# A change to a kernel

A Trainium2 kernel in raw Bass. Each change is traced through the code before it is run; then its result is given, and at the end why.

## The inputs

From the reference program:

~~~python
kernel_name = 'mk_metaformer_d1_conv_nchw256_r2_008c9d'
~~~

The reference program's inputs, by name, type and shape:

~~~text
x: float32 [4, 128, 32, 32]
L0_conv_qkv_cmp_w: float32 [128, 384]
L0_conv_qkv_cmp_b: float32 [384]
L0_conv_qkv_slc_w: float32 [128, 384]
L0_conv_qkv_slc_b: float32 [384]
L0_conv_cmpk_w1: float32 [2048, 256]
L0_conv_cmpk_b1: float32 [256]
L0_conv_cmpk_w2: float32 [256, 128]
L0_conv_cmpk_b2: float32 [128]
L0_conv_cmpv_w1: float32 [2048, 256]
L0_conv_cmpv_b1: float32 [256]
L0_conv_cmpv_w2: float32 [256, 128]
L0_conv_cmpv_b2: float32 [128]
L0_conv_pos_embed: float32 [1, 16, 128]
L0_conv_win_qkv_w: float32 [128, 384]
L0_conv_win_qkv_b: float32 [384]
L0_conv_win_proj_w: float32 [128, 128]
L0_conv_win_proj_b: float32 [128]
L0_conv_win_bias_table: float32 [169, 4]
L0_conv_proj_cmp_w: float32 [128, 128]
L0_conv_proj_cmp_b: float32 [128]
L0_conv_proj_slc_w: float32 [128, 128]
L0_conv_proj_slc_b: float32 [128]
L0_conv_gate_w1: float32 [128, 32]
L0_conv_gate_b1: float32 [32]
L0_conv_gate_w2: float32 [32, 3]
L0_conv_gate_b2: float32 [3]
L0_ffn_Wr: float32 [128, 8]
L0_ffn_br: float32 [8]
L0_ffn_ln_g: float32 [8, 128]
L0_ffn_ln_b: float32 [8, 128]
L0_ffn_W1: float32 [8, 128, 512]
L0_ffn_b1: float32 [8, 512]
L0_ffn_W2: float32 [8, 512, 128]
L0_ffn_b2: float32 [8, 128]
~~~

## The kernel

This version passes the check below. Parts that the changes do not touch are left out, as marked.

~~~python
import concourse.bass as bass
from concourse import mybir
from contextlib import ExitStack
F32 = mybir.dt.float32
U32 = mybir.dt.uint32
ALU = mybir.AluOpType
ACT = mybir.ActivationFunctionType
AX = mybir.AxisListType
B, C, H, W = 4, 128, 32, 32
N = H * W
NT = N // 128
HEADS, HD = 4, 32
SCALE = HD ** -0.5
KS = 4
NPOS = KS * KS
NBH = (H - KS) // 2 + 1
NB = NBH * NBH
M0, M1 = 128, NB - 128
NSEL = 16
NBLK = (H // KS) * (W // KS)
WS = 7
GRID = 5
WTOK = WS * WS
GH = C // 4
SIDE = 2 * WS - 1
NWIN = GRID * GRID
NPAIR = (NWIN + 1) // 2
NGRP = (NPAIR + 1) // 2
E, HF = 8, 512
HC = HF // 128
EPS_C, EPS_T = 1e-6, 1e-5
T_LAG = 2
NRING = T_LAG + 1
PSLOT = 6
O_LAG = 6
PW_LAG, OW_LAG = 2, 3
W_EARLY = 3
SEL_SP = 8
TOP_STEP = 3
SEL_STEP = NGRP-1
WPARTS = [(0, 10), (10, 10), (20, 5)]
ROW = C + 2
CAP = B * N + 128
NTILE = 2 * B * N // 128 + E
AHEAD = 2
NTAB = NTILE + 4
NPAD = NTAB - 2 * B * N // 128
ZROWS = 2 * B * N + (E + NPAD) * 128
O_B1, O_G, O_LB = HF, HF + HC, HF + HC + 1
W1X = HF + HC + 2
WPK = W1X + HC * C
TSTEP = 32
COLS = ["bq_c", "bk_c", "bv_c", "bq_s", "bk_s", "bv_s", "bq_w", "bk_w", "b1k0", "b1k1", "b1v0", "b1v1",
        "b2k", "gate_b1", "gate_b2", "br", "m0", "m1", "j", "j128"]
COL = {n: i for i, n in enumerate(COLS)}
COL_POS = len(COLS)
COL_DEST = COL_POS + NPOS
NCOL = COL_DEST + 2 * NT
ROW_BVW, ROW_B2V, ROW_PROJ, ROW_IOTA, ROW_BASE, ROW_STEP = 0, 128, 256, 640, 648, 656
NROW = ROW_STEP + TSTEP
def psum_plan(attention, tail, head):
    plan, uses, at = {}, [0] * 8, [0]
    def fill(*names, when=True, pair=False):
        if not when:
            return
        if pair and at[0] % 2:
            at[0] += 1
        for name in names:
            bank = at[0] % 8
            plan[name] = (bank, uses[bank])
            uses[bank] += 1
            at[0] += 1
    for s in "cs" if attention else "":
        for t in range(NT + T_LAG):
            if t < NT:
                fill(f"S{s}{t}a", f"S{s}{t}b", pair=True)
            if t >= NT and s == "c":
                fill(f"SW{t - NT}")
            if t == NT and s == "s":
                fill("xt0", "xt1", when=head)
            if t >= T_LAG:
                fill(f"T{s}{t - T_LAG}a", f"T{s}{t - T_LAG}b")
            if t == O_LAG:
                fill(f"O{s}0")
        if s == "c":
            fill("SW2", "qs0", "qs1", "imp", "Oc1")
            for g in range(PW_LAG, NGRP + OW_LAG):
                if W_EARLY <= g < NGRP:
                    fill(f"SW{g}")
                if 0 <= g - PW_LAG < NGRP:
                    fill(*(f"PW{p}" for p in pairs_of(g - PW_LAG)))
                if 0 <= g - OW_LAG < NGRP:
                    fill(f"OW{g - OW_LAG}")
                if g == SEL_STEP:
                    fill("ks", "vs")
            fill("vt")
    fill("xt0", "xt1", when=head and not attention)
    fill("Os1", *(f"pj{t}" for t in range(6)), when=tail)
    fill("xh0", "xh1", when=head)
    fill("pj6", "pj7", when=tail)
    fill("kc0", "kc1", "vc0", "vc1", "qc0", "qc1", "gh0", "gh1", "kw0", "kw1", "kw2", "qw0", "qw1", "qw2",
         "gz0", "gz1", "mk0", "mk1", "gt", when=head)
    fill("tt0", "tt1", when=tail)
    fill("mv0", when=head)
    fill("rl0", "rl1", when=tail)
    fill("vw0", "vw1", when=head)
    fill("rt", when=tail)
    fill(*(f"vw{g}" for g in range(2, NGRP)), "mv1", "k2", "v2", when=head)
    fill("rk", when=tail)
    return plan, uses
class Phase:
    def __init__(self, planned, base, turn=0):
        self.plan, self.uses = planned
        self.base, self.turn = base, turn
    def before(self, bank):
        return self.base[bank] + self.turn * self.uses[bank]
def pairs_of(g):
    return [p for p in (2 * g, 2 * g + 1) if p < NPAIR]
def pair_rows(p):
    return 64 * (len(windows_of(p)) - 1) + WTOK
def group_shape(g):
    return HEADS * len(pairs_of(g)), pair_rows(2 * g)
def windows_of(p):
    return [w for w in (2 * p, 2 * p + 1) if w < NWIN]
def build(nc, x, wqkv_c, wqkv_s, wqkv_w, w1k, w1v, w2k, w2v, gate_w1, gate_w2, projs, wr, fw1, fw2, fb1,
# ... lines 126 to 128 left out
    LINKS_FIRST, LINKS_MIDDLE = 7, 67
    def opening():
        return Phase(first, [0] * 8)
    def middle_one(b):
        return Phase(middle, first[1], b)
    def closing():
        return Phase(last_one, [first[1][k] + (B - 1) * middle[1][k] for k in range(8)])
    with ExitStack() as ctx:
        def sb(name, shape, dt=F32):
            return ctx.enter_context(nc.sbuf_tensor(name, shape, dt))
        def sem(name):
            return ctx.enter_context(nc.semaphore(name))
# ... lines 141 to 152 left out
        before = sb("before", [128, 128])
# ... lines 154 to 159 left out
        def col(name, p0=0, p1=128):
            return cols[p0:p1, COL[name]:COL[name] + 1]
# ... lines 162 to 185 left out
        v_sb = sb("v_sb", [128, 2, C])
# ... lines 187 to 191 left out
        R = sb("R", [128, 6192])
        PT = R[:, 0:2 * HEADS * PSLOT * 128].rearrange("p (a h n) -> p a h n", a=2, h=HEADS)
        pay = sb("pay", [128, 2, NT, ROW])
        at = [0]
        def part(n):
            at[0] += n
            return R[:, at[0] - n:at[0]]
        WIN = 2 * HEADS * WTOK
# ... lines 200 to 206 left out
        vselT = part(NSEL * NPOS)
# ... lines 208 to 242 left out
        Z = sb("Z", [128, NRING, HEADS])
# ... lines 244 to 267 left out
        ps = ctx.enter_context(nc.psum_tensor("ps", [128, 8 * 512], F32))
# ... lines 269 to 283 left out
        kbd_sel_ready, vselT_ready = sem("kbd_sel_ready"), sem("vselT_ready")
# ... lines 285 to 301 left out
        def bank(ph, name):
            k = ph.plan[name][0]
            return ps[:, 512 * k:512 * k + 512]
        def free_for(ph, name):
            k, n = ph.plan[name]
            return bank_read[k], ph.before(k) + n + 1
        def filled(ph, name):
            k, n = ph.plan[name]
            return bank_full[k], ph.before(k) + n + 1
        def copied(ph, name):
            k, n = ph.plan[name]
            return bank_read[k], ph.before(k) + n + 2
        def full_sem(ph, name):
            return bank_full[ph.plan[name][0]]
        def read_sem(ph, name):
            return bank_read[ph.plan[name][0]]
        def window(w):
            r, c = divmod(w, GRID)
            return WS * r, min(WS, H - WS * r), WS * c, min(WS, W - WS * c)
        def keys_to_blocks(eng, ops, ph, i):
            w0, nw = WPARTS[i]
            name = f"kw{i}"
            eng.wait_ge(zeroed, 7)
            eng.wait_ge(*filled(ph, name))
            for h in range(HEADS):
                p0, p1 = HD * h, HD * h + HD
                dst = kbdw[p0:p1, h, w0 * WTOK:(w0 + nw) * WTOK]
                src = bank(ph, name)[p0:p1, 0:nw * WTOK]
                if ops is nc.scalar:
                    last = ops.activation(dst, src, ACT.Identity, bias=col("bk_w", p0, p1))
                else:
                    last = ops.tensor_scalar(dst, src, col("bk_w", p0, p1), None, ALU.add)
            last.then_inc(read_sem(ph, name), 1)
        def hid(r):
            return ps[:, 512 * (2 + r % 2):512 * (2 + r % 2) + 512]
        def turned(r):
            return ps[:, 512 * (r % 2):512 * (r % 2) + C]
        def outputs(r):
            return ps[:, 512 * (4 + r % 2):512 * (4 + r % 2) + C]
# ... lines 341 to 367 left out
            def select_tokens(b):
                sp.wait_ge(xblk_ready, b + 1)
                sp.wait_ge(sel_ready, b + 1)
                sp.nop(nofuse=True)
                for i in range(SEL_SP):
                    idx = sp.value_load(topc[0:1, i:i + 1], min_val=0, max_val=NBLK - 1)
                    sp.dma_start(xg[:, i, :], xblk[:, bass.ds(idx, 1), :].rearrange("p a s -> p (a s)")).then_inc(xg_in, 16)
            def store_t(b):
                sp.wait_ge(t_ready, b + 1)
                sp.dma_start(t_d[bass.ds(b, 1), :, :].rearrange("a p n -> (a p) n") if not isinstance(b, int) else t_d[b, :, :],
                             r_P[:, 0:N]).then_inc(t_stored, 16)
# ... lines 379 to 400 left out
            def load_rows(i, k):
                row = sp.value_load(tab_i[0:1, 1, bass.ds(4 * i + k, 1)],
                                    min_val=0, max_val=E * CAP + (NPAD - 1) * 128)
                sp.dma_start(xrow[:, k, :], xs_d[bass.ds(row, 128), :]).then_inc(xrow_in[k], 16)
# ... lines 405 to 424 left out
        def _(pool):
# ... lines 426 to 438 left out
            def inverse_root(k):
                pool.wait_ge(var_ready, k + 1)
                gp.tensor_tensor(rstd[:, :], vpe[:, :], minus_half[:, :], ALU.pow).then_inc(rstd_ready, 1)
            def head(ph, b, norm):
                inverse_root(norm)
                pool.wait_ge(*copied(ph, "xh0"))
                pool.wait_ge(*copied(ph, "xh1"))
                pool.nop(nofuse=True)
                for wr in range(GRID):
                    nr = min(WS, H - WS * wr)
# ... lines 449 to 459 left out
            def windows(b):
                for g in range(NGRP + 1):
                    if g < NGRP:
                        n, np_ = group_shape(g)
                        pool.wait_ge(wmax_ready, b * NGRP + g + 1)
                        v = tw[g % 3][0:np_, 0:n * WTOK].rearrange("p (a m) -> p a m", m=WTOK)
                        gp.tensor_tensor(v, v, nmw[0:np_, g % 3, 0:n].unsqueeze(2).to_broadcast([np_, n, WTOK]),
                                         ALU.add).then_inc(wsub_ready, 1)
                    if g >= 1:
                        n, np_ = group_shape(g - 1)
                        k = (g - 1) % 3
                        pool.wait_ge(wrz_ready, b * NGRP + g)
                        v = ew[k][0:np_, 0:n * WTOK].rearrange("p (a m) -> p a m", m=WTOK)
                        gp.tensor_tensor(v, v, rZw[0:np_, k, 0:n].unsqueeze(2).to_broadcast([np_, n, WTOK]),
                                         ALU.mult).then_inc(wprob_ready, 1)
                    if g in (4, 5):
                        pool.wait_ge(sel_ready, b + 1)
                        pool.nop(nofuse=True)
                        n = (NSEL - SEL_SP) // 2
                        for i in range(SEL_SP + n * (g - 4), SEL_SP + n * (g - 3)):
                            idx = pool.value_load(topc[0:1, i:i + 1], min_val=0, max_val=NBLK - 1)
                            last = gp.tensor_copy(xg[:, i, :], xblk[:, bass.ds(idx, 1), :].rearrange("p a s -> p (a s)"))
                        last.then_inc(xg_ready, 1)
            def scatter_rows(b):
                for k in range(2):
                    pool.wait_ge(pay2_ready if k else pay_ready, b + 1)
                    pool.nop(nofuse=True)
                    for t in range(NT):
                        gp.indirect_dma_start(xs_d, bass.IndirectOffsetOnAxis(pos[:, NT * k + t:NT * k + t + 1], 0),
                                              pay[:, k, t, :], None).then_inc(scattered, 16)
            head(opening(), 0, 0)
            with pool.Fori(0, B - 1) as b:
# ... lines 492 to 496 left out
                pool.wait_ge(scattered, 16 * 2 * NT * (b + 1))
                pool.nop(nofuse=True)
                gp.memset(token[:, :], 0.0).then_inc(place_free, 1)
            windows(B - 1)
# ... lines 501 to 503 left out
            def weight_and_place(i, n):
                k, turn = n % 4, i + n // 4
                pool.wait_ge(xrow_in[k], 16 * turn + 16)
                if not isinstance(turn, int) or turn > 0:
                    pool.wait_ge(y_out[k], 16 * turn)
                pool.nop(nofuse=True)
                gp.tensor_copy(wd[:, k, :], xrow[:, k, C:C + 2]).then_inc(wd_ready, 1)
            def outputs_out(i):
                for r in range(4):
                    weight_and_place(i, r + 1)
                    pool.wait_ge(wd_ready, 4 * i + r + 1)
                    pool.wait_ge(y_ready, 4 * i + r + 3)
                    pool.nop(nofuse=True)
                    gp.indirect_dma_start(z_d, bass.IndirectOffsetOnAxis(wd[:, r, 1:2].bitcast(U32), 0),
                                          yrow[:, r, :], None).then_inc(y_out[r], 16)
# ... lines 519 to 523 left out
        def _(act):
            sc = nc.scalar
            def hidden_units(ph, name, a):
                h, bias = {"mk": (hk, "b1k"), "mv": (hv, "b1v")}[name]
                act.wait_ge(*filled(ph, f"{name}{a}"))
                sc.activation(h[:, a, :], bank(ph, f"{name}{a}")[:, 0:NB], ACT.Gelu,
                              bias=col(f"{bias}{a}")).then_inc(read_sem(ph, f"{name}{a}"), 1)
            def attention(ph, b):
                def exps(s, base, t, m):
                    act.wait_ge(max_ready, b * 2 * NT + base + t + 1)
                    for h in range(HEADS):
                        name = f"S{s}{t}{'ab'[h // 2]}"
                        last = sc.activation(Pb[t % NRING][:, h, 0:m], bank(ph, name)[:, (h % 2) * m:(h % 2) * m + m], ACT.Exp,
                                             bias=nmx[:, t % NRING, h:h + 1], accum_out=Z[:, t % NRING, h:h + 1])
                        if h % 2:
                            last.then_inc(read_sem(ph, name), 1)
                def second_chunk(s, t, m1):
                    name = f"T{s}{t}b"
                    act.wait_ge(*filled(ph, name))
                    dst = PT[0:m1, 1, :, 128 * (t % PSLOT):128 * (t % PSLOT) + 128]
                    src = bank(ph, name)[0:m1, :].rearrange("p (h n) -> p h n", h=HEADS)
                    if s == "c":
                        sc.activation(dst, src, ACT.Copy, accum_out=impacc[0:m1, 1, t:t + 1]).then_inc(read_sem(ph, name), 1)
                    else:
                        sc.activation(dst, src, ACT.Copy).then_inc(read_sem(ph, name), 1)
                act.wait_ge(t_stored, 16 * b + 16)
                for t in range(NT + T_LAG):
                    if t < NT:
                        exps("c", 0, t, NB)
                    if t >= T_LAG:
                        second_chunk("c", t - T_LAG, M1)
                for g in range(NGRP + OW_LAG):
                    if g < NGRP:
                        n, np_ = group_shape(g)
                        act.wait_ge(wsub_ready, b * NGRP + g + 1)
                        sc.activation(ew[g % 3][0:np_, 0:n * WTOK], tw[g % 3][0:np_, 0:n * WTOK], ACT.Exp)\
                          .then_inc(wexp_ready, 1)
                    if 0 <= g - PW_LAG < NGRP:
                        for p in pairs_of(g - PW_LAG):
                            np_ = pair_rows(p)
                            act.wait_ge(*filled(ph, f"PW{p}"))
                            sc.activation(ptw[0:WTOK, p % 4, :, 0:np_],
                                          bank(ph, f"PW{p}")[0:WTOK, :].rearrange("p (h n) -> p h n", h=HEADS)[:, :, 0:np_],
                                          ACT.Copy).then_inc(read_sem(ph, f"PW{p}"), 1)
                act.wait_ge(*filled(ph, "vt"))
                sc.activation(v_sb[:, :, :].rearrange("p a c -> p (a c)"), bank(ph, "vt")[:, 0:2 * C],
                              ACT.Copy).then_inc(read_sem(ph, "vt"), 1)
                for t in range(NT + T_LAG):
                    if t < NT:
                        exps("s", NT, t, 256)
                    if t >= T_LAG:
                        second_chunk("s", t - T_LAG, 128)
            def seam(ph, t, h):
                if t is not None:
                    sc.activation(x_res, x_tok[:, :, :], ACT.Copy).then_inc(xres_ready, 1)
                    act.wait_ge(xres_ready, t + 1)
                if h is not None:
                    for i in range(2):
                        act.wait_ge(*filled(ph, f"xt{i}"))
                        sc.activation(x_tok[:, 4 * i:4 * i + 4, :].rearrange("p t c -> p (t c)"), bank(ph, f"xt{i}"),
                                      ACT.Copy).then_inc(read_sem(ph, f"xt{i}"), 1)
                    for i in range(2):
                        act.wait_ge(*filled(ph, f"xh{i}"))
                        sc.activation(xhatT[:, 16 * i:16 * i + 16, :].rearrange("p r c -> p (r c)"), bank(ph, f"xh{i}"),
                                      ACT.Copy).then_inc(read_sem(ph, f"xh{i}"), 1)
                    for i in range(2):
                        act.wait_ge(*filled(ph, f"kc{i}"))
                        sc.activation(kcT[:, 16 * i:16 * i + 16, :].rearrange("p r c -> p (r c)"), bank(ph, f"kc{i}"),
                                      ACT.Identity, bias=col("bk_c")).then_inc(read_sem(ph, f"kc{i}"), 1)
                    for i in range(2):
                        act.wait_ge(*filled(ph, f"gh{i}"))
                        sc.activation(gh[:, 512 * i:512 * i + 512], bank(ph, f"gh{i}"), ACT.Gelu,
                                      bias=col("gate_b1")).then_inc(read_sem(ph, f"gh{i}"), 1)
                    keys_to_blocks(act, sc, ph, 1)
                    keys_to_blocks(act, sc, ph, 2)
                    for i in (0, 2):
                        w0, nw = WPARTS[i]
                        act.wait_ge(*filled(ph, f"qw{i}"))
                        sc.activation(qwT[:, w0 * WTOK:(w0 + nw) * WTOK], bank(ph, f"qw{i}")[:, 0:nw * WTOK],
                                      ACT.Identity, bias=col("bq_w")).then_inc(read_sem(ph, f"qw{i}"), 1)
                    for i in range(2):
                        act.wait_ge(*filled(ph, f"gz{i}"))
                        sc.activation(gz[0:3, 512 * i:512 * i + 512], bank(ph, f"gz{i}")[0:3, :], ACT.Identity,
                                      bias=col("gate_b2", 0, 3)).then_inc(read_sem(ph, f"gz{i}"), 1)
                    for a in range(2):
                        hidden_units(ph, "mk", a)
                    act.wait_ge(*filled(ph, "gt"))
                    sc.activation(ge[:, :, :].rearrange("p t g -> p (t g)"), bank(ph, "gt")[:, 0:3 * NT], ACT.Exp,
                                  scale=-1.0).then_inc(read_sem(ph, "gt"), 1)
                if t is not None:
                    for i in range(2):
                        act.wait_ge(*filled(ph, f"tt{i}"))
                        sc.activation(xtT[:, 512 * i:512 * i + 512], bank(ph, f"tt{i}"), ACT.Copy)\
                          .then_inc(read_sem(ph, f"tt{i}"), 1)
                if h is not None:
                    hidden_units(ph, "mv", 0)
                if t is not None:
                    for i in range(2):
                        act.wait_ge(*filled(ph, f"rl{i}"))
                        sc.activation(gr[0:E, 512 * i:512 * i + 512], bank(ph, f"rl{i}")[0:E, :], ACT.Identity,
                                      bias=col("br", 0, E)).then_inc(read_sem(ph, f"rl{i}"), 1)
                if t is not None:
                    act.wait_ge(xn_ready, 2 * t + 2)
                    sc.activation(pay[:, 1, :, 0:C], pay[:, 0, :, 0:C], ACT.Copy).then_inc(pay2_ready, 1)
                    act.wait_ge(ldif_ready, t + 1)
                    sc.activation(ldif[:, 1, :], ldif[:, 0, :], ACT.Exp).then_inc(lexp_ready, 1)
                if h is not None:
                    hidden_units(ph, "mv", 1)
# ... lines 632 to 644 left out
            def expert_weights(i, n):
                e = act.value_load(tab_i[0:1, 0, bass.ds(4 * i + n, 1)], min_val=0, max_val=E - 1)
                sc.activation(wx[:, n % 4, :], fw_sb[:, bass.ds(e, 1), 0:W1X].rearrange("p a n -> p (a n)"), ACT.Copy)\
                  .then_inc(wx_ready, 1)
            def hidden(r, n):
                act.wait_ge(h_full, n)
                for c in range(HC):
                    last = sc.activation(hT[:, r % 2, c, :], hid(r)[:, C * c:C * c + C], ACT.Gelu,
                                         bias=wx[:, r, O_B1 + c:O_B1 + c + 1])
                last.then_inc(h_ready, 1)
# ... lines 655 to 674 left out
        def _(dve):
# ... lines 676 to 684 left out
            def link(ins):
                links[1] += 1
                ins.then_inc(dve_done, 1)
                dve.wait_ge(dve_done, links[0] + links[1])
            def normalise(k, src, dst, eps, ready, started=None):
# ... lines 690 to 700 left out
                for t in range(NT):
                    last = ve.tensor_scalar(dst[:, t, :], src[:, t, :], mv[:, t, 0:1], rstd[:, t:t + 1],
                                            ALU.subtract, ALU.mult)
                    if t % 4 == 3:
                        last.then_inc(ready, 1)
            def queries(ph, name, bias):
                for i in range(2):
                    dve.wait_ge(*filled(ph, f"{name}{i}"))
                    ve.tensor_scalar(qT[:, 512 * i:512 * i + 512], bank(ph, f"{name}{i}"), col(bias), SCALE,
                                     ALU.add, ALU.mult).then_inc(read_sem(ph, f"{name}{i}"), 1)
            def branch_output(ph, s, i, dst):
                dve.wait_ge(*filled(ph, f"O{s}{i}"))
                ve.tensor_copy(dst[:, 512 * i:512 * i + 512], bank(ph, f"O{s}{i}")).then_inc(read_sem(ph, f"O{s}{i}"), 1)
            def attention(ph, b):
                def maxima(s, t, m):
                    dve.wait_ge(*filled(ph, f"S{s}{t}a"))
                    dve.wait_ge(*filled(ph, f"S{s}{t}b"))
                    k = ph.plan[f"S{s}{t}a"][0]
                    v = ps[:, 512 * k:512 * k + 1024].rearrange("p (a n) -> p a n", a=2)[:, :, 0:2 * m]
                    ve.tensor_reduce(nmx[:, t % NRING, :].rearrange("p (a h) -> p a h", a=2),
                                     v.rearrange("p a (h m) -> p a h m", h=2), AX.X, ALU.max, negate=True)\
                      .then_inc(max_ready, 1)
                def divide(s, t, m):
                    dve.wait_ge(*copied(ph, f"S{s}{t}b"))
                    link(ve.reciprocal(rZ[:, t % NRING, :], Z[:, t % NRING, :]))
                    for h in range(HEADS):
                        v = Pb[t % NRING][:, h, 0:m]
                        last = ve.tensor_scalar(v, v, rZ[:, t % NRING, h:h + 1],
                                                None, ALU.mult)
                    last.then_inc(prob_ready, 1)
                def first_chunk(s, t):
                    name = f"T{s}{t}a"
                    dve.wait_ge(*filled(ph, name))
                    dst = PT[:, 0, :, 128 * (t % PSLOT):128 * (t % PSLOT) + 128]
                    src = bank(ph, name).rearrange("p (h n) -> p h n", h=HEADS)
                    if s == "c":
                        ve.tensor_scalar(dst, src, 1.0, None, ALU.mult, ALU.add,
                                         accum_out=impacc[:, 0, t:t + 1]).then_inc(read_sem(ph, name), 1)
                    else:
                        ve.tensor_copy(dst, src).then_inc(read_sem(ph, name), 1)
                def window_scores(g):
                    n, np_ = group_shape(g)
                    k, m = g % 3, n * WTOK
                    dve.wait_ge(*filled(ph, f"SW{g}"))
                    if n > HEADS:
                        ve.scalar_tensor_tensor(
                            out=tw[k][0:np_, 0:m].rearrange("p (a m) -> p a m", a=2),
                            in0=bank(ph, f"SW{g}")[0:np_, 0:m].rearrange("p (a m) -> p a m", a=2), scalar=SCALE,
                            in1=wbias[0:np_, :, :].rearrange("p h m -> p (h m)").unsqueeze(1)
                            .to_broadcast([np_, 2, HEADS * WTOK]),
                            op0=ALU.mult, op1=ALU.add).then_inc(read_sem(ph, f"SW{g}"), 1)
                    else:
                        ve.scalar_tensor_tensor(
                            out=tw[k][0:np_, 0:m], in0=bank(ph, f"SW{g}")[0:np_, 0:m], scalar=SCALE,
                            in1=wbias[0:np_, :, :].rearrange("p h m -> p (h m)"),
                            op0=ALU.mult, op1=ALU.add).then_inc(read_sem(ph, f"SW{g}"), 1)
                    dve.wait_ge(*copied(ph, f"SW{g}"))
                    ve.tensor_reduce(nmw[0:np_, k, 0:n], tw[k][0:np_, 0:m].rearrange("p (a m) -> p a m", m=WTOK),
                                     AX.X, ALU.max, negate=True).then_inc(wmax_ready, 1)
                def window_sums(g):
                    n, np_ = group_shape(g)
                    k = (g) % 3
                    dve.wait_ge(wexp_ready, b * NGRP + g + 1)
                    link(ve.tensor_reduce(Zw[0:np_, k, 0:n],
                                          ew[k][0:np_, 0:n * WTOK].rearrange("p (a m) -> p a m", m=WTOK),
                                          AX.X, ALU.add))
                    ve.reciprocal(rZw[0:np_, k, 0:n], Zw[0:np_, k, 0:n]).then_inc(wrz_ready, 1)
                def tiles(s, m, dst):
                    for t in range(NT + T_LAG):
                        if t < NT:
                            maxima(s, t, m)
                        if 1 <= t <= NT:
                            divide(s, t - 1, m)
                        if t >= T_LAG:
                            first_chunk(s, t - T_LAG)
                        if t >= NT and s == "c":
                            window_scores(t - NT)
                        if t == O_LAG + 1:
                            branch_output(ph, s, 0, dst)
                dve.wait_ge(bias_in, 32)
                tiles("c", NB, ocT)
                dve.wait_ge(*copied(ph, f"Tc{NT - 1}a"))
                dve.wait_ge(*copied(ph, f"Tc{NT - 1}b"))
                ve.tensor_reduce(impcol[:, 0:1], impacc[:, 0, :], AX.X, ALU.add)
                ve.tensor_reduce(impcol[0:M1, 1:2], impacc[0:M1, 1, :], AX.X, ALU.add).then_inc(impcol_ready, 1)
                window_sums(0)
                window_scores(2)
                queries(ph, "qs", "bq_s")
                window_sums(1)
                def top_blocks():
                    dve.wait_ge(*filled(ph, "imp"))
                    ve.tensor_copy(imprun[0:1, 0, :], bank(ph, "imp")[0:1, 0:NB]).then_inc(read_sem(ph, "imp"), 1)
                    dve.wait_ge(*copied(ph, "imp"))
                    dve.nop(nofuse=True)
                    link(ve.max(top[0:1, 0:8], imprun[0:1, 0, :]))
                    dve.nop(nofuse=True)
                    ve.max_index(topi[0:1, 0:8], top[0:1, 0:8], imprun[0:1, 0, :])
                    link(ve.match_replace(imprun[0:1, 1, :], top[0:1, 0:8], imprun[0:1, 0, :], -1.0))
                    dve.nop(nofuse=True)
                    link(ve.max(top[0:1, 8:16], imprun[0:1, 1, :]))
                    dve.nop(nofuse=True)
                    link(ve.max_index(topi[0:1, 8:16], top[0:1, 8:16], imprun[0:1, 1, :]))
                    ve.tensor_scalar(topc[0:1, :], topi[0:1, :], float(NBLK - 1), None, ALU.min).then_inc(sel_ready, 1)
                branch_output(ph, "c", 1, ocT)
                def flip(name, bias):
                    dve.wait_ge(*filled(ph, name))
                    ve.tensor_scalar(kdup[:, :, :, :],
                                     bank(ph, name)[:, 0:NSEL * NPOS].rearrange("p (k s) -> p k s", s=NPOS)
                                     .unsqueeze(2).to_broadcast([128, NSEL, 2, NPOS]),
                                     col(bias), None, ALU.add).then_inc(read_sem(ph, name), 1)
                    dve.wait_ge(*copied(ph, name))
                    link(ve.transpose(kflip[:, :, :, :].rearrange("p k a s -> p (k a s)"),
                                      kdup[:, :, :, :].rearrange("p k a s -> p (k a s)")))
                    link(ve.tensor_scalar(khalf[:, :, :], kflip[:, :, 0, :], col("m0"), None, ALU.mult))
                def selected_keys():
                    flip("ks", "bk_s")
                    for h in range(HEADS):
                        p0, p1 = HD * h, HD * h + HD
                        last = ve.scalar_tensor_tensor(
                            out=kbd[p0:p1, h, :].rearrange("p (k i) -> p k i", i=NPOS), in0=kflip[p0:p1, :, 1, :],
                            scalar=col("m1", p0, p1), in1=khalf[p0:p1, :, :], op0=ALU.mult, op1=ALU.add)
                    last.then_inc(kbd_sel_ready, 1)
                    dve.wait_ge(kbd_sel_ready, b + 1)
                def selected_values():
                    flip("vs", "bv_s")
                    ve.scalar_tensor_tensor(
                        out=vselT[:, :].rearrange("p (k i) -> p k i", i=NPOS), in0=kflip[:, :, 1, :],
                        scalar=col("m1"), in1=khalf[:, :, :], op0=ALU.mult, op1=ALU.add).then_inc(vselT_ready, 1)
                for g in range(PW_LAG, NGRP + OW_LAG):
                    if W_EARLY <= g < NGRP:
                        window_scores(g)
                    if W_EARLY <= g <= NGRP:
                        window_sums(g - 1)
                    if g == TOP_STEP:
                        top_blocks()
                    if 0 <= g - OW_LAG < NGRP:
                        q = g - OW_LAG
                        dve.wait_ge(*filled(ph, f"OW{q}"))
                        for w in range(4 * q, min(4 * q + 4, NWIN)):
                            r0, nr, c0, ncol = window(w)
                            last = ve.tensor_copy(
# ... lines 842 to 844 left out
                        last.then_inc(read_sem(ph, f"OW{q}"), 1)
                    if g == SEL_STEP + 1:
                        selected_keys()
                    if g == SEL_STEP + 2:
                        selected_values()
                tiles("s", 256, osT)
# ... lines 851 to 865 left out
            def values(ph):
                for g in range(NGRP):
                    n = min(4, NWIN - 4 * g)
                    dve.wait_ge(*filled(ph, f"vw{g}"))
                    ve.tensor_tensor(vw[:, 4 * g:4 * g + n, :],
                                     bank(ph, f"vw{g}")[0:WTOK, 0:n * C].rearrange("p (w c) -> p w c", c=C),
                                     rows[0:WTOK, ROW_BVW:ROW_BVW + C].unsqueeze(1).to_broadcast([WTOK, n, C]),
                                     ALU.add).then_inc(read_sem(ph, f"vw{g}"), 1)
            def rows_of_picks(ph):
                dve.wait_ge(*filled(ph, "rk"))
                ve.tensor_tensor(rkb[:, :, :], bank(ph, "rk")[:, 0:NT * E].rearrange("p (t e) -> p t e", e=E),
                                 rows[:, ROW_BASE:ROW_BASE + E].unsqueeze(1).to_broadcast([128, NT, E]),
                                 ALU.add).then_inc(read_sem(ph, "rk"), 1)
                ve.tensor_copy(cum[:, 0, :], cum[:, NT, :])
                dve.wait_ge(*copied(ph, "rk"))
                for i in range(2):
                    last = ve.tensor_tensor(oneh[:, i, :, :], oneh[:, i, :, :], rkb[:, :, :], ALU.mult)
                link(last)
                link(ve.tensor_reduce(posf[:, :, :], oneh[:, :, :, :], AX.X, ALU.add))
                ve.tensor_copy(pos[:, :], posf[:, :, :].rearrange("p k t -> p (k t)")).then_inc(pay_ready, 1)
            def seam(ph, t_, h, norm):
# ... lines 887 to 895 left out
                if h is not None:
# ... lines 897 to 903 left out
                    for i in range(2):
                        dve.wait_ge(*filled(ph, f"vc{i}"))
                        ve.tensor_scalar(vcT[:, 16 * i:16 * i + 16, :].rearrange("p r c -> p (r c)"), bank(ph, f"vc{i}"),
                                         col("bv_c"), None, ALU.add).then_inc(read_sem(ph, f"vc{i}"), 1)
                    queries(ph, "qc", "bq_c")
                    keys_to_blocks(dve, ve, ph, 0)
                    dve.wait_ge(*filled(ph, "qw1"))
                    w0, nw = WPARTS[1]
                    ve.tensor_scalar(qwT[:, w0 * WTOK:(w0 + nw) * WTOK], bank(ph, "qw1")[:, 0:nw * WTOK],
                                     col("bq_w"), None, ALU.add).then_inc(read_sem(ph, "qw1"), 1)
                if t_ is not None:
                    for t in range(4, NT):
                        dve.wait_ge(*copied(ph, f"pj{t}"))
# ... lines 917 to 930 left out
                if t_ is not None:
# ... lines 932 to 934 left out
                    dve.wait_ge(*copied(ph, "rt"))
                    dve.nop(nofuse=True)
                    for t in range(NT):
                        last = ve.max(lmax[:, t, :], lg[:, t, :])
# ... lines 939 to 979 left out
            def step(ins):
                done[0] += 1
                ins.then_inc(table_step, 1)
                dve.wait_ge(table_step, done[0])
# ... lines 984 to 1003 left out
            def expert_input(i, n):
                r = n % 4
                dve.wait_ge(wx_ready, 4 * i + n + 1)
                dve.wait_ge(tr_full, 4 * i + n + 1)
                ve.tensor_scalar(xe[:, r % 2, :], turned(r), wx[:, r, O_G:O_G + 1], wx[:, r, O_LB:O_LB + 1],
                                 ALU.mult, ALU.add).then_inc(xe_ready, 1)
            def tiles4(i):
                for r in range(4):
                    expert_input(i, r + AHEAD)
                    e = dve.value_load(tab_i[0:1, 0, bass.ds(4 * i + r, 1)], min_val=0, max_val=E - 1)
                    dve.wait_ge(y_full, 4 * i + r + 1)
                    ve.tensor_tensor(yb[:, r % 2, :], outputs(r), b2_all[:, bass.ds(e * C, C)], ALU.add).then_inc(yb_ready, 1)
                    dve.wait_ge(wd_ready, 4 * i + r + 1)
                    if not isinstance(i, int):
                        dve.wait_ge(y_out[r], 16 * i)
                    dve.wait_ge(yb_ready, 4 * i + r + 1)
                    ve.tensor_scalar(yrow[:, r, :], yb[:, r % 2, :], wd[:, r, 0:1], None, ALU.mult).then_inc(y_ready, 1)
# ... lines 1021 to 1034 left out
        def _(pe):
            mm, tr = nc.tensor.matmul, nc.tensor.transpose
            def transposes(ph, name, srcs, k, m):
                pe.wait_ge(*free_for(ph, name))
                for j, src in enumerate(srcs):
                    last = tr(bank(ph, name)[0:m, k * j:k * j + k], src, ident[0:k, 0:k])
                last.then_inc(full_sem(ph, name), 1)
            def project(ph, name, weights, rhs, n, m=128):
                pe.wait_ge(*free_for(ph, name))
                dst = bank(ph, name)[0:m, 0:n]
                mm(dst, weights, rhs, start=True, stop=True).then_inc(full_sem(ph, name), 1)
            def pixels(i):
                return xhatT[:, 16 * i:16 * i + 16, :]
            def pixels(i):
                return xhatT[:, 16 * i:16 * i + 16, :]
            def branch_output(ph, s, i, chunks):
                for k in "ab":
                    pe.wait_ge(*copied(ph, f"T{s}{4 * i + 3}{k}"))
                name = f"O{s}{i}"
                pe.wait_ge(*free_for(ph, name))
                for t0, t1 in ((0, 4),) if i == 0 else ((4, PSLOT), (PSLOT, NT)):
                    o, n = 128 * (t0 % PSLOT), 128 * (t1 - t0)
                    for a, m in enumerate(chunks):
                        for h in range(HEADS):
                            last = mm(bank(ph, name)[HD * h:HD * h + HD, 128 * (t0 - 4 * i):128 * (t1 - 4 * i)],
                                      v_sb[0:m, a, HD * h:HD * h + HD], PT[0:m, a, h, o:o + n],
                                      start=(a == 0), stop=(a == 1))
                last.then_inc(full_sem(ph, name), 1)
            def window_scores(ph, g):
                pe.wait_ge(*free_for(ph, f"SW{g}"))
                for i, p in enumerate(pairs_of(g)):
                    for j, w in enumerate(windows_of(p)):
                        last = mm(bank(ph, f"SW{g}")[64 * j:64 * j + WTOK, HEADS * WTOK * i:HEADS * WTOK * (i + 1)],
                                  qwT[:, WTOK * w:WTOK * w + WTOK], kbdw[:, :, WTOK * w:WTOK * w + WTOK],
                                  start=True, stop=True)
                last.then_inc(full_sem(ph, f"SW{g}"), 1)
            def image_by_tokens(ph, h):
                pe.wait_ge(x_in, h * 16 + 16)
                for i in range(2):
                    transposes(ph, f"xt{i}", [x_sb[:, 512 * i + 128 * j:512 * i + 128 * j + 128] for j in range(4)], 128, 128)
            def window_values(ph, gs):
                for g in gs:
                    pe.wait_ge(*free_for(ph, f"vw{g}"))
                    for w in range(4 * g, min(4 * g + 4, NWIN)):
                        last = mm(bank(ph, f"vw{g}")[0:WTOK, C * (w % 4):C * (w % 4) + C], xwin[:, w, :],
                                  qkvw_sb[:, 2 * C:3 * C], start=True, stop=True)
                    last.then_inc(full_sem(ph, f"vw{g}"), 1)
            def value_layer(ph, a):
                pe.wait_ge(*free_for(ph, f"mv{a}"))
                for s in range(NPOS):
                    r, c = divmod(s, KS)
                    last = mm(bank(ph, f"mv{a}")[:, 0:NB],
                              w1v_sb[:, s, C * a:C * a + C], vcT[:, r:r + 2 * NBH - 1:2, c:c + 2 * NBH - 1:2],
                              start=(s == 0), stop=(s == NPOS - 1))
                last.then_inc(full_sem(ph, f"mv{a}"), 1)
            def branches_by_tokens(ph, ts):
                for t in ts:
                    name = f"pj{t}"
                    pe.wait_ge(*free_for(ph, name))
                    for i, src in enumerate((ocT[:, 128 * t:128 * t + 128], osT[:, 128 * t:128 * t + 128],
                                             owT[:, 128 * t:128 * t + 128])):
                        last = mm(bank(ph, name)[:, C * i:C * i + C], src, proj_sb[:, i, :], start=True, stop=True)
                    last.then_inc(full_sem(ph, name), 1)
            def attention(ph, b, following):
                def tiles(s, base, chunks):
                    mk = sum(chunks)
                    for t in range(NT + T_LAG):
                        if t < NT:
                            for k in range(2):
                                name = f"S{s}{t}{'ab'[k]}"
                                pe.wait_ge(*free_for(ph, name))
                                mm(bank(ph, name)[:, 0:2 * mk], qT[:, 128 * t:128 * t + 128],
                                   kbd[:, 2 * k:2 * k + 2, 0:mk], start=True, stop=True).then_inc(full_sem(ph, name), 1)
                        if t >= NT and s == "c":
                            window_scores(ph, t - NT)
                        if t == NT and s == "s" and following is not None:
                            image_by_tokens(ph, following)
                        q = t - T_LAG
                        if q >= 0:
                            pe.wait_ge(prob_ready, b * 2 * NT + base + q + 1)
                            for a, m in enumerate(chunks):
                                name = f"T{s}{q}{'ab'[a]}"
                                transposes(ph, name, [Pb[q % NRING][:, h, M0 * a:M0 * a + m] for h in range(HEADS)], 128, m)
                        if t == O_LAG:
                            branch_output(ph, s, 0, chunks)
                tiles("c", 0, (M0, M1))
                window_scores(ph, 2)
                pe.wait_ge(tail_in, 64)
                for i in range(2):
                    project(ph, f"qs{i}", qkvs_sb[:, 0:C], pixels(i), 512)
                pe.wait_ge(impcol_ready, b + 1)
                pe.wait_ge(*free_for(ph, "imp"))
                mm(bank(ph, "imp")[0:1, 0:M0], impcol[:, 0:1], ident[:, :], start=True, stop=True)
                mm(bank(ph, "imp")[0:1, M0:NB], impcol[0:M1, 1:2], ident[0:M1, 0:M1], start=True, stop=True)\
                    .then_inc(full_sem(ph, "imp"), 1)
                branch_output(ph, "c", 1, (M0, M1))
                for g in range(PW_LAG, NGRP + OW_LAG):
                    if W_EARLY <= g < NGRP:
                        window_scores(ph, g)
                    if 0 <= g - PW_LAG < NGRP:
                        q = g - PW_LAG
                        pe.wait_ge(wprob_ready, b * NGRP + q + 1)
                        for i, p in enumerate(pairs_of(q)):
                            np_ = pair_rows(p)
                            pe.wait_ge(*free_for(ph, f"PW{p}"))
                            pe.nop(nofuse=True)
                            for h in range(HEADS):
                                o = (HEADS * i + h) * WTOK
                                last = tr(bank(ph, f"PW{p}")[0:WTOK, 128 * h:128 * h + np_],
                                          ew[q % 3][0:np_, o:o + WTOK], ident[0:np_, 0:np_])
                            last.then_inc(full_sem(ph, f"PW{p}"), 1)
                    if 0 <= g - OW_LAG < NGRP:
                        q = g - OW_LAG
                        pe.wait_ge(*free_for(ph, f"OW{q}"))
                        for i, p in enumerate(pairs_of(q)):
                            pe.wait_ge(*copied(ph, f"PW{p}"))
                            pe.nop(nofuse=True)
                            for j, w in enumerate(windows_of(p)):
                                for h in range(HEADS):
# ... lines 1154 to 1156 left out
                        last.then_inc(full_sem(ph, f"OW{q}"), 1)
                    if g == SEL_STEP:
                        pe.wait_ge(xg_in, 16 * SEL_SP * (b + 1))
                        pe.wait_ge(xg_ready, 2 * b + 2)
                        for name, k in (("ks", 1), ("vs", 2)):
                            project(ph, name, qkvs_sb[:, C * k:C * k + C],
                                    xg[:, :, :].rearrange("p k s -> p (k s)"), NSEL * NPOS)
                pe.wait_ge(vselT_ready, b + 1)
                transposes(ph, "vt", [vselT[:, 128 * a:128 * a + 128] for a in range(2)], 128, 128)
                for i in range(2):
                    pe.wait_ge(*copied(ph, f"qs{i}"))
                pe.nop(nofuse=True)
                pe.wait_ge(kbd_sel_ready, b + 1)
                pe.wait_ge(*copied(ph, "vt"))
                tiles("s", NT, (128, 128))
            def seam(ph, t_, h):
                if h is not None and t_ is None:
                    image_by_tokens(ph, h)
                if t_ is not None:
                    branch_output(ph, "s", 1, (128, 128))
                    pe.wait_ge(*copied(ph, "Oc1"))
                    pe.wait_ge(*copied(ph, "Os1"))
                    pe.wait_ge(*copied(ph, f"OW{NGRP - 1}"))
                    branches_by_tokens(ph, range(6))
                if h is not None:
# ... lines 1182 to 1289 left out
            def turn_rows(r, loaded):
                pe.wait_ge(xrow_in[r], loaded)
                tr(turned(r), xrow[:, r, 0:C], ident[:, :]).then_inc(tr_full, 1)
            def first_layer(r, n):
                pe.wait_ge(xe_ready, n)
                for c in range(HC):
                    last = mm(hid(r)[:, C * c:C * c + C], wx[:, r, C * c:C * c + C], xe[:, r % 2, :], start=True, stop=True)
                last.then_inc(h_full, 1)
# ... lines 1298 to 1322 left out
def kernel(**inputs):
# ... lines 1324 to 1328 left out
    def put(name, v):
        v = v.reshape(-1)
        cols[:v.size, COL[name]] = v
    L = C // NPOS
# ... lines 1333 to 1385 left out
    aps = {k: nc.dram_tensor(k, v.shape, F32, kind="ExternalInput").ap() for k, v in arrays.items()}
    out = nc.dram_tensor("out", (B, C, N), F32, kind="ExternalOutput").ap()
    for name, shape in (("xs_d", (E * CAP + NPAD * 128, ROW)), ("z_d", (ZROWS, C)), ("t_d", (B, 128, N))):
        aps[name] = nc.dram_tensor(name, shape, F32, kind="Internal").ap()
# ... lines 1390 to 1393 left out
~~~

## The check

Each version is built for the chip and then run in the instruction-level simulator with its race detector on. The run must end, and the outputs must be finite and agree with the reference within bounds. A version can fail by a data race, a semaphore race, a deadlock, NaN or inf, wrong values, a read of memory that it has not written, or a refusal by the build. The simulator fills memory that was never written with NaN and refuses most reads of bytes that still belong to an earlier tile.

## Change 1, to the kernel above

~~~diff
--- before.py
+++ after.py
@@ -34,10 +34,9 @@
 PSLOT = 6
 O_LAG = 6
 PW_LAG, OW_LAG = 2, 3
-W_EARLY = 3
+W_EARLY = 2
 SEL_SP = 8
-TOP_STEP = 3
-SEL_STEP = NGRP-1
+SEL_STEP = NGRP-2
 WPARTS = [(0, 10), (10, 10), (20, 5)]
 ROW = C + 2
 CAP = B * N + 128
@@ -78,14 +77,16 @@
                 fill(f"SW{t - NT}")
             if t == NT and s == "s":
                 fill("xt0", "xt1", when=head)
+            if t == T_LAG and s == "s":
+                fill("vt")
             if t >= T_LAG:
                 fill(f"T{s}{t - T_LAG}a", f"T{s}{t - T_LAG}b")
             if t == O_LAG:
                 fill(f"O{s}0")
         if s == "c":
-            fill("SW2", "qs0", "qs1", "imp", "Oc1")
-            for g in range(PW_LAG, NGRP + OW_LAG):
-                if W_EARLY <= g < NGRP:
+            fill("qs0", "qs1", "imp", "Oc1")
+            for g in range(W_EARLY, NGRP + OW_LAG):
+                if g < NGRP:
                     fill(f"SW{g}")
                 if 0 <= g - PW_LAG < NGRP:
                     fill(*(f"PW{p}" for p in pairs_of(g - PW_LAG)))
@@ -93,7 +94,6 @@
                     fill(f"OW{g - OW_LAG}")
                 if g == SEL_STEP:
                     fill("ks", "vs")
-            fill("vt")
     fill("xt0", "xt1", when=head and not attention)
     fill("Os1", *(f"pj{t}" for t in range(6)), when=tail)
     fill("xh0", "xh1", when=head)
@@ -472,11 +472,11 @@
                         v = ew[k][0:np_, 0:n * WTOK].rearrange("p (a m) -> p a m", m=WTOK)
                         gp.tensor_tensor(v, v, rZw[0:np_, k, 0:n].unsqueeze(2).to_broadcast([np_, n, WTOK]),
                                          ALU.mult).then_inc(wprob_ready, 1)
-                    if g in (4, 5):
+                    if g in (3, 4):
                         pool.wait_ge(sel_ready, b + 1)
                         pool.nop(nofuse=True)
                         n = (NSEL - SEL_SP) // 2
-                        for i in range(SEL_SP + n * (g - 4), SEL_SP + n * (g - 3)):
+                        for i in range(SEL_SP + n * (g - 3), SEL_SP + n * (g - 2)):
                             idx = pool.value_load(topc[0:1, i:i + 1], min_val=0, max_val=NBLK - 1)
                             last = gp.tensor_copy(xg[:, i, :], xblk[:, bass.ds(idx, 1), :].rearrange("p a s -> p (a s)"))
                         last.then_inc(xg_ready, 1)
@@ -565,12 +565,13 @@
                             sc.activation(ptw[0:WTOK, p % 4, :, 0:np_],
                                           bank(ph, f"PW{p}")[0:WTOK, :].rearrange("p (h n) -> p h n", h=HEADS)[:, :, 0:np_],
                                           ACT.Copy).then_inc(read_sem(ph, f"PW{p}"), 1)
-                act.wait_ge(*filled(ph, "vt"))
-                sc.activation(v_sb[:, :, :].rearrange("p a c -> p (a c)"), bank(ph, "vt")[:, 0:2 * C],
-                              ACT.Copy).then_inc(read_sem(ph, "vt"), 1)
                 for t in range(NT + T_LAG):
                     if t < NT:
                         exps("s", NT, t, 256)
+                    if t == T_LAG:
+                        act.wait_ge(*filled(ph, "vt"))
+                        sc.activation(v_sb[:, :, :].rearrange("p a c -> p (a c)"), bank(ph, "vt")[:, 0:2 * C],
+                                      ACT.Copy).then_inc(read_sem(ph, "vt"), 1)
                     if t >= T_LAG:
                         second_chunk("s", t - T_LAG, 128)
             def seam(ph, t, h):
@@ -595,7 +596,6 @@
                         sc.activation(gh[:, 512 * i:512 * i + 512], bank(ph, f"gh{i}"), ACT.Gelu,
                                       bias=col("gate_b1")).then_inc(read_sem(ph, f"gh{i}"), 1)
                     keys_to_blocks(act, sc, ph, 1)
-                    keys_to_blocks(act, sc, ph, 2)
                     for i in (0, 2):
                         w0, nw = WPARTS[i]
                         act.wait_ge(*filled(ph, f"qw{i}"))
@@ -783,10 +783,8 @@
                 dve.wait_ge(*copied(ph, f"Tc{NT - 1}b"))
                 ve.tensor_reduce(impcol[:, 0:1], impacc[:, 0, :], AX.X, ALU.add)
                 ve.tensor_reduce(impcol[0:M1, 1:2], impacc[0:M1, 1, :], AX.X, ALU.add).then_inc(impcol_ready, 1)
+                queries(ph, "qs", "bq_s")
                 window_sums(0)
-                window_scores(2)
-                queries(ph, "qs", "bq_s")
-                window_sums(1)
                 def top_blocks():
                     dve.wait_ge(*filled(ph, "imp"))
                     ve.tensor_copy(imprun[0:1, 0, :], bank(ph, "imp")[0:1, 0:NB]).then_inc(read_sem(ph, "imp"), 1)
@@ -801,6 +799,7 @@
                     dve.nop(nofuse=True)
                     link(ve.max_index(topi[0:1, 8:16], top[0:1, 8:16], imprun[0:1, 1, :]))
                     ve.tensor_scalar(topc[0:1, :], topi[0:1, :], float(NBLK - 1), None, ALU.min).then_inc(sel_ready, 1)
+                top_blocks()
                 branch_output(ph, "c", 1, ocT)
                 def flip(name, bias):
                     dve.wait_ge(*filled(ph, name))
@@ -826,13 +825,11 @@
                     ve.scalar_tensor_tensor(
                         out=vselT[:, :].rearrange("p (k i) -> p k i", i=NPOS), in0=kflip[:, :, 1, :],
                         scalar=col("m1"), in1=khalf[:, :, :], op0=ALU.mult, op1=ALU.add).then_inc(vselT_ready, 1)
-                for g in range(PW_LAG, NGRP + OW_LAG):
-                    if W_EARLY <= g < NGRP:
+                for g in range(W_EARLY, NGRP + OW_LAG):
+                    if g < NGRP:
                         window_scores(g)
-                    if W_EARLY <= g <= NGRP:
+                    if g <= NGRP:
                         window_sums(g - 1)
-                    if g == TOP_STEP:
-                        top_blocks()
                     if 0 <= g - OW_LAG < NGRP:
                         q = g - OW_LAG
                         dve.wait_ge(*filled(ph, f"OW{q}"))
@@ -907,6 +904,7 @@
                                          col("bv_c"), None, ALU.add).then_inc(read_sem(ph, f"vc{i}"), 1)
                     queries(ph, "qc", "bq_c")
                     keys_to_blocks(dve, ve, ph, 0)
+                    keys_to_blocks(dve, ve, ph, 2)
                     dve.wait_ge(*filled(ph, "qw1"))
                     w0, nw = WPARTS[1]
                     ve.tensor_scalar(qwT[:, w0 * WTOK:(w0 + nw) * WTOK], bank(ph, "qw1")[:, 0:nw * WTOK],
@@ -1109,6 +1107,9 @@
                             window_scores(ph, t - NT)
                         if t == NT and s == "s" and following is not None:
                             image_by_tokens(ph, following)
+                        if t == T_LAG and s == "s":
+                            pe.wait_ge(vselT_ready, b + 1)
+                            transposes(ph, "vt", [vselT[:, 128 * a:128 * a + 128] for a in range(2)], 128, 128)
                         q = t - T_LAG
                         if q >= 0:
                             pe.wait_ge(prob_ready, b * 2 * NT + base + q + 1)
@@ -1116,9 +1117,11 @@
                                 name = f"T{s}{q}{'ab'[a]}"
                                 transposes(ph, name, [Pb[q % NRING][:, h, M0 * a:M0 * a + m] for h in range(HEADS)], 128, m)
                         if t == O_LAG:
+                            if s == "s":
+                                pe.wait_ge(*copied(ph, "vt"))
+                                pe.nop(nofuse=True)
                             branch_output(ph, s, 0, chunks)
                 tiles("c", 0, (M0, M1))
-                window_scores(ph, 2)
                 pe.wait_ge(tail_in, 64)
                 for i in range(2):
                     project(ph, f"qs{i}", qkvs_sb[:, 0:C], pixels(i), 512)
@@ -1128,8 +1131,8 @@
                 mm(bank(ph, "imp")[0:1, M0:NB], impcol[0:M1, 1:2], ident[0:M1, 0:M1], start=True, stop=True)\
                     .then_inc(full_sem(ph, "imp"), 1)
                 branch_output(ph, "c", 1, (M0, M1))
-                for g in range(PW_LAG, NGRP + OW_LAG):
-                    if W_EARLY <= g < NGRP:
+                for g in range(W_EARLY, NGRP + OW_LAG):
+                    if g < NGRP:
                         window_scores(ph, g)
                     if 0 <= g - PW_LAG < NGRP:
                         q = g - PW_LAG
@@ -1161,13 +1164,10 @@
                         for name, k in (("ks", 1), ("vs", 2)):
                             project(ph, name, qkvs_sb[:, C * k:C * k + C],
                                     xg[:, :, :].rearrange("p k s -> p (k s)"), NSEL * NPOS)
-                pe.wait_ge(vselT_ready, b + 1)
-                transposes(ph, "vt", [vselT[:, 128 * a:128 * a + 128] for a in range(2)], 128, 128)
                 for i in range(2):
                     pe.wait_ge(*copied(ph, f"qs{i}"))
                 pe.nop(nofuse=True)
                 pe.wait_ge(kbd_sel_ready, b + 1)
-                pe.wait_ge(*copied(ph, "vt"))
                 tiles("s", NT, (128, 128))
             def seam(ph, t_, h):
                 if h is not None and t_ is None:
~~~

### Trace

1. Hunks in order.
- Constants: `W_EARLY` 3→2, `TOP_STEP` removed, `SEL_STEP` 6→5 (`NGRP`=7).
- `psum_plan`: `SW2` moves after `Oc1`; `vt` moves into the "s" tiles at t=2. Every later bank can shift.
- Pool: the xg copies move from g 4,5 to g 3,4.
- ACT attention: the `vt`→`v_sb` copy moves to s-tile t=2.
- ACT seam and DVE seam: `keys_to_blocks(…, 2)` moves from ACT to DVE (`kw2`, `kbdw`).
- DVE attention: `queries("qs")` moves earlier; `window_scores(2)` and `window_sums(1)` move into the loop at g=2; `top_blocks()` moves before `branch_output("c",1)`.
- PE: `SW2` in the loop; `vt` transposes at s t=2; the wait on copied `vt` moves to t=6.

2. Banks, c part. t=0..7: S0 0,1; S1 2,3; S2 4,5; T0 6,7; S3 0,1; T1 2,3; S4 4,5; T2 6,7; S5 0,1; T3 2,3; S6 4,5; T4 6,7; Oc0 0; S7 skips to 2,3; T5 4,5. Then SW0 6, T6 7,0, SW1 1, T7 2,3. After these, qs 4,5, imp 6, Oc1 7.
Loop: g=2 SW2 0, PW0 1, PW1 2. g=3 SW3 3, PW2 4, PW3 5, OW0 6. g=4 SW4 7, PW4 0, PW5 1, OW1 2. g=5 SW5 3, PW6 4, PW7 5, OW2 6, ks 7, vs 0. g=6 SW6 1, PW8 2, PW9 3, OW3 4. g=7 PW10 5, PW11 6, OW4 7. g=8 PW12 0, OW5 1. g=9 OW6 2.
PE issues in this order: SW, PW, OW, then `if g == SEL_STEP`. The plan and the PE agree.

3. Can a bank wait close a cycle in that loop? OW0 (6) needs imp read, and DVE reads it in `top_blocks()` before its loop. SW4 (7) needs Oc1 read, also before the loop. PW8 (2) needs OW1, read by DVE at g=4. OW4 (7) at PE g=7 needs ks read; DVE does this in `selected_keys()` at g=6, after OW3 (PE g=6). PW12 (0) at PE g=8 needs vs read, done in `selected_values()` at DVE g=7 after OW4. Every needed read comes from an earlier step, so none blocks.

4. Banks, s part. The next position is 3, so S0 skips to 4,5; S1 6,7; S2 0,1; vt 2; T0 3,4; S3 skips to 6,7; T1 0,1; S4 2,3; T2 4,5; S5 6,7; T3 0,1; S6 2,3; T4 4,5; Os0 6; S7 0,1; T5 2,3; xt 4,5 (middle); T6 6,7; T7 0,1. All S pairs are even and adjacent, as `maxima` needs. PE at t=2 issues S2, vt, T0, matching the plan. S4 (2) waits for vt read, which ACT does at t=2 after `exps("s",…,2)`; T0a (3) is read by DVE at t=2. T6 (6) at t=8 needs Os0, read by DVE at t=7. No cycle appears.

5. Window pipeline counts. `window_scores` runs 0,1 in tiles, then g=2..6. `window_sums` runs 0, then g-1 for g=2..7, giving 1..6. Seven of each, so `wmax_ready` and `wrz_ready` still rise by 7 per batch. `link` calls are only moved, so `LINKS_MIDDLE = 67` needs no change.
Progress: Pool runs sub(0), sub(1), mult(0), sub(2), mult(1). PE at g=3 needs mult(1), hence sub(2), hence DVE `window_scores(2)` at g=2, which needs PE SW2 at g=2. PE at g=2 needs only mult(0), supplied by `window_sums(0)` before the DVE loop. It advances.
Reuse of slot 0: `window_scores(3)` writes `tw[0]` after `window_sums(0)` waited on `wexp_ready`, so exp(0) has read it. Before exp(3), ACT has waited for PW0/PW1 filled, so PE has read `ew[0]`.

6. Selection. Pool at g=3 waits `sel_ready, b + 1`; DVE raises it in `top_blocks()`, needing imp, which needs `impcol_ready`, raised earlier. At g=3 indices 8..11 are copied, at g=4 12..15: `SEL_SP + n*(g-3)` to `SEL_SP + n*(g-2)`, n=4. `xg_ready` reaches 2b+2 after g=4. PE at g=5 first needs wprob for q=3, mult(3), which Pool issues at g=4 just before those copies. ks can therefore start.

7. Does the earlier `sel_ready` expose memory? Formerly DVE waited for Oc1 filled before selection; now imp is enough, while PE may still be reading `PT` and `v_sb` for Oc1. SP then writes `xg`, and DVE writes `imprun`, `top`, `topi`, `topc`. `PT` covers `R[:, 0:6144]`. If `xg` or `imprun` were carved from `R` by `part`, their writes would be unordered with the Oc1 reads. The declarations of both are left out. Nothing printed puts either in `R`, so no collision is shown, but this stays open.

8. Do the other `R` users move? `vselT` is in `R`. PE transposes it at s t=2, before T0. The first `PT` writes of the s part are DVE `first_chunk("s",0)` and ACT `second_chunk`, which wait on Ts0a and Ts0b filled, both issued after vt. The Trainium skill states that TensorE matmuls start and complete in program order, so those signals imply the vt reads are over. S0 to S2 write no `PT`. This closes.

9. `v_sb`: ACT overwrites it after `filled(ph, "vt")`. PE issued the Oc1 reads earlier on its ordered queue. The first s reader is Os0 at t=6, behind `pe.wait_ge(*copied(ph, "vt"))`. Os1 comes later still. By then bank 2 has also carried S4 and S6, whose counts are higher; the wait is already met through S4's `free_for`. Removing the earlier wait leaves no reader uncovered.

10. `qT`: DVE `queries("qs")` waits for qs filled, which PE issues after all c scores. PE reads it in s only after `copied` qs0 and qs1. `window_sums(0)` now follows and has no tie to `qT`.

11. `kw2` on DVE. `keys_to_blocks(dve, ve, ph, 2)` covers columns 980 to 1225, separate from parts 0 and 1. The PSUM source and the `col` scalar start in the same partitions as for part 0; the operation is `tensor_scalar` with fp32 output to SBUF, legal on VectorE. `zeroed` was already waited for. In the middle plan kw2 sits on bank 7, previously vc0, which DVE reads before. The next user of bank 7 is `gt`, whose `free_for` makes PE see the DVE increment long before SW5 and SW6 read `kbdw`. The PE part of the seam is left out; by plan order kw2 directly follows kw1, and DVE was already waiting on kw0. kw1 needs kc1 (6) read, by ACT, early. No cycle appears.

12. The tail shifts by two banks (Os1 0→2, through rk 0), and all its waits are formed from the plan. `before` uses the same plan's counts for the next phase. pj1 and pj2 take xt's banks 4 and 5, which ACT reads in the seam after `x_res`. That copy's wait is its own `xres_ready`, so it does not depend on pj. The expert phase uses fixed banks whose opening waits are left out.

13. Weighing. No printed line gives a cycle, a wrong count or an uncovered read. The riskiest proved access is the later `vselT` read, closed by TensorE order and the Ts0 filled waits. The one real exposure is step 7: if `xg` lies in `R`, a data race would come first. Without that line, the forecast is a pass with moderate confidence.

Verdict before the run: it passes the check (chance of passing: 60 in 100).

### Result

The version passed the check.

## Why change 1 passed

A near version deadlocked:

~~~text
DeadlockException: Deadlock detected!
simulate(): machine quiescent with 25 timeline(s) still parked — deadlock:
  Core 0: PE waits for ACT, ACT waits for PL, PL waits for DVE, DVE waits for PE.
  The program has branches, so an instruction said to be still to come may never run.
  Core 0: PE is stuck at I-4548 (Matmult, kernel.py:1067): bank_read7 (Sem115) is 9 and must be >= 10. ACT I-1546 (Activation, kernel.py:546) adds 1 on each pass of its loop, and ACT is stuck in that loop at I-1643; 31 more inst
~~~

From that version to this one (the hunks that bear on the fault; 11 others are left out):

~~~diff
--- before.py
+++ after.py
@@ -35,8 +35,7 @@
 O_LAG = 6
 PW_LAG, OW_LAG = 2, 3
-W_EARLY = 3
+W_EARLY = 2
 SEL_SP = 8
-TOP_STEP = 4
-SEL_STEP = NGRP-1
+SEL_STEP = NGRP-2
 WPARTS = [(0, 10), (10, 10), (20, 5)]
 ROW = C + 2
@@ -84,7 +85,7 @@
                 fill(f"O{s}0")
         if s == "c":
-            fill("SW2", "qs0", "qs1", "imp", "Oc1")
-            for g in range(PW_LAG, NGRP + OW_LAG):
-                if W_EARLY <= g < NGRP:
+            fill("qs0", "qs1", "imp", "Oc1")
+            for g in range(W_EARLY, NGRP + OW_LAG):
+                if g < NGRP:
                     fill(f"SW{g}")
                 if 0 <= g - PW_LAG < NGRP:
@@ -802,4 +800,5 @@
                     link(ve.max_index(topi[0:1, 8:16], top[0:1, 8:16], imprun[0:1, 1, :]))
                     ve.tensor_scalar(topc[0:1, :], topi[0:1, :], float(NBLK - 1), None, ALU.min).then_inc(sel_ready, 1)
+                top_blocks()
                 branch_output(ph, "c", 1, ocT)
                 def flip(name, bias):
@@ -827,11 +826,9 @@
                         out=vselT[:, :].rearrange("p (k i) -> p k i", i=NPOS), in0=kflip[:, :, 1, :],
                         scalar=col("m1"), in1=khalf[:, :, :], op0=ALU.mult, op1=ALU.add).then_inc(vselT_ready, 1)
-                for g in range(PW_LAG, NGRP + OW_LAG):
-                    if W_EARLY <= g < NGRP:
+                for g in range(W_EARLY, NGRP + OW_LAG):
+                    if g < NGRP:
                         window_scores(g)
-                    if W_EARLY <= g <= NGRP:
+                    if g <= NGRP:
                         window_sums(g - 1)
-                    if g == TOP_STEP:
-                        top_blocks()
                     if 0 <= g - OW_LAG < NGRP:
                         q = g - OW_LAG
~~~

The easiest place to break was the read of the `imp` bank. In this version `imp` takes bank 6 and `Oc1` bank 7. `OW0` reuses bank 6 and `SW4` reuses bank 7. The line `top_blocks()` placed before `branch_output(ph, "c", 1, ocT)` makes DVE read both banks before its loop, so neither PE wait depends on a later DVE step.

The near version had `fill("SW2", "qs0", "qs1", "imp", "Oc1")`, which puts `imp` on bank 7 and, eight fills later (at g=4), `SW4` on bank 7 again. With `TOP_STEP = 4`, DVE at g=4 ran `window_scores(g)`, which waits for `SW4`, before `top_blocks()`, which reads `imp`. PE could not fill `SW4` until `imp` was read.

The numbers fit: bank 7 has four uses in the opening, then T0b, T2b, T4b, T6a and `imp`, so `SW4` needs 4+5+1 = 10, and 9 means `imp` unread. The stuck `Matmult` is likely the one in `window_scores`. The message names an ACT instruction as an incrementer, but by the code the missing increment is DVE's. The rule comes from the code's `free_for`. The passing kernel had the same bank plan, and `TOP_STEP = 3` protected it.

The trace in hindsight. The forecast was right. Step 3 decided it: `imp` and `Oc1` are read before the DVE loop, so `OW0` and `SW4` cannot block. The bank lists of steps 2 and 4, and the two-bank shift with `kw2` on bank 7 in steps 11 and 12, recount correctly. Step 7 rested on left-out declarations of `xg` and `imprun`; the pass shows that the simulator found no such race. Steps 11 and 12 rested partly on the left-out PE seam and expert phase, and the pass settles for the simulator that they run to the end. Nothing here was run on a chip.

To carry over. When a PSUM ring plan or the step of a consumer is moved, find the next user of each bank and check that the previous content is read before the reading engine waits for that next user's fill.
